# A change to a kernel

A Trainium2 kernel in raw Bass for eight cores. Each change is traced through the code before it is run; then its result is given, and at the end why.

## The inputs

From the reference program:

~~~python
kernel_name = 'mk_sandwich_d1_jaxref_1024_f1374e'
def setup_inputs(seed: int = 0):
    np.random.seed(seed)
    _w = jnp.asarray
    def _L0_attn_setup():
        import math
        import jax, jax.numpy as jnp
        import numpy as np
        D_MODEL = 1024
        N_HEADS = 16
        D_K = D_MODEL // N_HEADS
        EPS = 1e-06
        def _kernel_feats(data, P):
            norm = 1.0 / math.sqrt(math.sqrt(D_K))
            proj = jnp.einsum('bhnd,fd->bhnf', data * norm, P)
            return jax.nn.relu(proj) + 1e-06
        key = jax.random.key(seed)
        ks = jax.random.split(key, 10)
        B, N = (4, 8192)
        s = 1.0 / math.sqrt(D_MODEL)
        inp = {'x': jax.random.normal(ks[0], (B, N, D_MODEL), jnp.float32), 'Wq': jax.random.normal(ks[1], (D_MODEL, D_MODEL), jnp.float32) * s, 'bq': jnp.zeros((D_MODEL,), jnp.float32), 'Wk': jax.random.normal(ks[2], (D_MODEL, D_MODEL), jnp.float32) * s, 'bk': jnp.zeros((D_MODEL,), jnp.float32), 'Wv': jax.random.normal(ks[3], (D_MODEL, D_MODEL), jnp.float32) * s, 'bv': jnp.zeros((D_MODEL,), jnp.float32), 'Wo': jax.random.normal(ks[4], (D_MODEL, D_MODEL), jnp.float32) * s, 'bo': jnp.zeros((D_MODEL,), jnp.float32), 'P': jax.random.normal(ks[5], (D_K, D_K), jnp.float32)}
        return inp
    _L0_attn_in = _L0_attn_setup()
    def _L0_ffn_setup():
        import jax, jax.numpy as jnp
        import numpy as np
        MANT_BITS = 8
        _PWL_X = jnp.linspace(-4.0, 4.0, 33, dtype=jnp.float32)
        _PWL_Y = 0.5 * _PWL_X * (1.0 + jax.lax.erf(_PWL_X / jnp.sqrt(jnp.float32(2.0))))
        def float2fix(x, mantissa_bits):
            s = jnp.float32(2.0 ** mantissa_bits)
            q = jnp.round(x * s) / s
            return x + jax.lax.stop_gradient(q - x)
        def pwlin_gelu_basic(x, mantissa_bits_in, mantissa_bits_out):
            xq = float2fix(x, mantissa_bits_in)
            y = jnp.interp(xq, _PWL_X, _PWL_Y)
            y = jnp.where(xq > 4.0, xq, jnp.where(xq < -4.0, jnp.float32(0.0), y))
            return float2fix(y, mantissa_bits_out)
        key = jax.random.key(seed)
        k_x, k_w1, k_b1, k_w2, k_b2 = jax.random.split(key, 5)
        dim, ff_dim = (1024, 4096)
        B, S = (32, 512)
        sc1 = 1.0 / np.sqrt(dim)
        sc2 = 1.0 / np.sqrt(ff_dim)
        return {'x': jax.random.normal(k_x, (B, S, dim), dtype=jnp.float32), 'w1': jax.random.uniform(k_w1, (dim, ff_dim), jnp.float32, -sc1, sc1), 'b1': jax.random.uniform(k_b1, (ff_dim,), jnp.float32, -sc1, sc1), 'w2': jax.random.uniform(k_w2, (ff_dim, dim), jnp.float32, -sc2, sc2), 'b2': jax.random.uniform(k_b2, (dim,), jnp.float32, -sc2, sc2)}
    _L0_ffn_in = _L0_ffn_setup()
    _d = {
        "L0_attn_x": _L0_attn_in["x"],
        "L0_attn_Wq": _L0_attn_in["Wq"],
        "L0_attn_bq": _L0_attn_in["bq"],
        "L0_attn_Wk": _L0_attn_in["Wk"],
        "L0_attn_bk": _L0_attn_in["bk"],
        "L0_attn_Wv": _L0_attn_in["Wv"],
        "L0_attn_bv": _L0_attn_in["bv"],
        "L0_attn_Wo": _L0_attn_in["Wo"],
        "L0_attn_bo": _L0_attn_in["bo"],
        "L0_attn_P": _L0_attn_in["P"],
        "L0_ffn_w1": _L0_ffn_in["w1"],
        "L0_ffn_b1": _L0_ffn_in["b1"],
        "L0_ffn_w2": _L0_ffn_in["w2"],
        "L0_ffn_b2": _L0_ffn_in["b2"],
    }
    _x0 = _d["L0_attn_x"]
    _d["L0_attn_x"] = jax.random.normal(jax.random.fold_in(jax.random.key(seed), 1), (32, 2048, 1024), dtype=_x0.dtype)
    del _x0
    return _d
~~~

## The kernel

This version passes the check below. Parts that the changes do not touch are left out, as marked.

~~~python
import contextlib
import numpy as np
import ml_dtypes
import concourse.bass as bass
import concourse.mybir as mybir
from concourse.bass_utils import run_bass_kernel_spmd
F32 = mybir.dt.float32
BF16 = mybir.dt.bfloat16
I32 = mybir.dt.int32
AF = mybir.ActivationFunctionType
ALU = mybir.AluOpType
BFNP = ml_dtypes.bfloat16
B, N, D, H, DK, FF = 32, 2048, 1024, 16, 64, 4096
NCORES = 8
BCORE = B // NCORES
NT = BCORE * N // 128
NBLK = NT // 2
NQ = 8
LAG = 3
CNORM = float(DK ** -0.25)
EPS_LN = 1e-5
EPS_ATT = 1e-6
MAGIC = 49152.0
class Prog:
    ENGS = ("T", "V", "S", "G", "Y")
    def __init__(self, nc, es):
        self.nc, self.es = nc, es
        self.sem, self.count = {}, {}
        self.ops = {e: [] for e in self.ENGS}
        self.seen = {e: {} for e in self.ENGS}
        for e in ("T", "V", "S", "G"):
            self.semaphore(e)
    def semaphore(self, name):
        if name not in self.sem:
            self.sem[name] = self.es.enter_context(self.nc.semaphore("s_" + name))
            self.count[name] = 0
        return self.sem[name]
    def emit(self, eng, fn, waits, sig, step, own):
        sem = self.semaphore(sig) if sig else None
# ... lines 40 to 53 left out
        def run(h):
            for s, v in (todo[:-1] if own else todo):
                h.wait_ge(s, v)
            ins = fn(h)
            if own and todo:
                ins.wait_op(todo[-1][0], todo[-1][1], "sem-ge")
            if sem is not None:
                ins.then_inc(sem, step)
        self.ops[eng].append(run)
        return tok
    def V(self, fn, *waits, own=True):
        return self.emit("V", fn, waits, "V", 1, own)
    def S(self, fn, *waits, own=True):
        return self.emit("S", fn, waits, "S", 1, own)
    def G(self, fn, *waits):
        return self.emit("G", fn, waits, "G", 1, True)
    def T(self, fn, *waits, sig=False):
        return self.emit("T", fn, waits, "T" if sig else None, 1, False)
    def dma(self, eng, sig, out, in_, *waits):
        return self.emit(eng, lambda h: h.dma_start(out=out, in_=in_), waits, sig, 16, False)
    def done(self, eng, sig):
        n = self.count[sig]
        s = self.sem[sig]
        self.ops[eng].append(lambda h: h.wait_ge(s, n))
def build_program():
    nc = bass.Bass("TRN2", target_bir_lowering=False)
    def inp(name, shape, dt=F32):
        return nc.dram_tensor(name, shape, dt, kind="ExternalInput").ap()
# ... lines 82 to 99 left out
    yout = nc.dram_tensor("yout", [BCORE, N, D], F32, kind="ExternalOutput").ap()
    qscr = nc.dram_tensor("qscr", [NBLK, 128, 8, 256], BF16).ap()
    mscr = nc.dram_tensor("mscr", [BCORE, 128, 8 * D], BF16).ap()
    w2scr = nc.dram_tensor("w2scr", [128, 32 * D], BF16).ap()
    xtile = [xin[t // 16, (t % 16) * 128:(t % 16) * 128 + 128, :] for t in range(NT)]
    ytile = [yout[t // 16, (t % 16) * 128:(t % 16) * 128 + 128, :] for t in range(NT)]
    es = contextlib.ExitStack()
    with es:
        p = Prog(nc, es)
        base = 16512
        KB = 1024
        def sb(name, kb, cols, dt):
            off = base + int(kb * KB)
            return nc.alloc_sbuf_tensor_at(name, [128, cols], dt, offset=off, align_bytes=32)[:]
# ... lines 114 to 124 left out
        xr = [sb(f"xr{i}", k, D, F32) for i, k in enumerate((128, 132, 136, 140, 156, 160))]
# ... lines 126 to 149 left out
        rr = [sb(f"rr{i}", 112 + 4 * i, D, F32) for i in range(2)]
# ... lines 151 to 165 left out
        junk = sb("junk", 202.5, D, BF16)
# ... lines 167 to 172 left out
        st = sb("st", 206.75, 96, F32)
# ... lines 174 to 176 left out
        c_half, c_q, c_seg, c_mag = (cst[:, k:k + 1] for k in range(4))
        bk = [es.enter_context(nc.psum_tensor(f"bk{i}", [128, 512], F32)) for i in range(8)]
        bk = [b[:] for b in bk]
        psT = bk[4].bitcast(BF16)
        def chunks(ap, n=4):
            return ap.rearrange("p (c j) -> p c j", c=n)
# ... lines 183 to 185 left out
        def load_w(name, k, dst, src, *w):
            return p.dma("Y", f"{name}{k}", seg3(dst, 8)[:, 2 * k:2 * k + 2, :],
                         rows(src)[:, 2 * k:2 * k + 2, :], *w)
        def cast_w(k, dst, src, t_src):
            a, b = (slice((2 * k + i) * D, (2 * k + i + 1) * D) for i in range(2))
            return [p.V(lambda v: v.tensor_copy(out=dst[:, a], in_=src[:, a]), t_src),
                    p.S(lambda s: s.copy(out=dst[:, b], in_=src[:, b]), t_src)]
        for out, src in ((pbf, pbd_d), (idb, idb_d), (bqn, bq_d), (bkn, bk_d)):
            t_c0 = p.dma("Y", "c0", out, src)
        t_x[0] = p.dma("Y", "x0", xr[0], xtile[0])
        t_wk = [load_w("lk", k, wkf, wk_n) for k in range(4)]
        t_x[1] = p.dma("Y", "x1", xr[1], xtile[1])
        t_wv = [load_w("lv", k, wvf, wv_t) for k in range(4)]
        for t in range(2, 4):
            t_x[t] = p.dma("Y", f"x{t}", xr[t], xtile[t])
        t_one = p.V(lambda v: v.memset(one, 1.0))
        t_z = p.V(lambda v: v.memset(sel, 0.0))
        for col, val in ((c_half, -0.5), (c_q, 0.25), (c_seg, -31.5 / 64.0), (c_mag, MAGIC)):
# ... lines 204 to 212 left out
        def ln_stats(t):
            c = 12 * (t % 2)
            s6 = st[:, c:c + 12]
            a = p.V(lambda v: v.bn_stats(out=s6[:, 0:6], in_=xr[t % 4][:, 0:512]), t_x[t], t_mv.get(t - 2))
            b = p.V(lambda v: v.bn_stats(out=s6[:, 6:12], in_=xr[t % 4][:, 512:1024]))
            return b, s6
        def ln_aggr(t, b, s6):
            t_mv[t] = p.V(lambda v: v.bn_aggr(out=mv[:, 2 * t:2 * t + 2], in_=s6), b)
            ve = st[:, 24 + t % 4:25 + t % 4]
            g = p.G(lambda g: g.tensor_scalar(out=ve, in0=mv[:, 2 * t + 1:2 * t + 2], scalar1=1.0,
                                              scalar2=EPS_LN, op0=ALU.mult, op1=ALU.add),
                    t_mv[t], t_rs.get(t - 4))
            t_rs[t] = p.G(lambda g: g.tensor_tensor(out=rsA[:, t:t + 1], in0=ve, in1=c_half,
                                                    op=ALU.pow), g, t_cst)
        t_tp, t_te = {}, {}
        def ln_apply(t):
            t_xn[t] = p.V(lambda v: v.tensor_scalar(
                out=xn[t % 2], in0=xr[t % 4], scalar1=mv[:, 2 * t:2 * t + 1],
                scalar2=rsA[:, t:t + 1], op0=ALU.subtract, op1=ALU.mult),
                t_mv[t], t_rs[t], t_tp.get(t - 2))
        def load_x(t):
            t_x[t] = p.dma("Y", f"x{t % 4}", xr[t % 4], xtile[t], t_xn[t - 4])
        t_qmm = {}
        def ln_transpose(t, free):
            for c in range(8):
                tt = p.T(lambda e, c=c: e.transpose(psT[:, c * 128:c * 128 + 128],
                                                    in_=xn[t % 2][:, c * 128:c * 128 + 128],
                                                    identity=idb),
                         *((t_xn[t], free) if c == 0 else ()), sig=(c == 7))
            t_tp[t] = tt
        def ln_evac(t):
            q = (t % 4) * 128
            t_te[t] = p.V(lambda v: v.tensor_copy(out=xnT[(t // 4) % 2][:, :, q:q + 128],
                                                  in_=chunks(psT, 8)),
                          t_tp[t], t_qmm.get(t // 4 - 2))
        def ln_transpose_dma(t):
            q = (t % 4) * 128
            t_te[t] = p.emit("Y", lambda h: h.dma_start_transpose(
                out=xnT[(t // 4) % 2][:, :, q:q + 128], in_=xn[t % 2]),
                (t_xn[t], t_qmm.get(t // 4 - 2)), f"t{t % 2}", 16, False)
            t_tp[t] = t_te[t]
        t_fe = {}
        def fold(name, hf, src, dst, banks, t_src, ev):
            for d in range(8):
                n = hf * 8 + d
                i = banks[n % len(banks)]
                for c in range(4):
                    o = (hf * 4 + c) * D + d * 128
                    tt = p.T(lambda e, o=o, c=c, i=i: e.matmul(
                        bk[i][:, c * 128:c * 128 + 128], lhsT=src[:, o:o + 128], rhs=pbb,
                        start=(c == 0), stop=(c == 3)),
                        *((*t_src[4 * hf:4 * hf + 4], t_pbb, *t_free.get(i, ())) if c == 0 else ()),
                        sig=(c == 3))
                out = dst[:, d * D + hf * 512:d * D + hf * 512 + 512]
                if ev[n % len(ev)] == "S":
                    t_free[i] = [p.S(lambda s, out=out, i=i: s.copy(out=out, in_=bk[i]), tt)]
                else:
                    t_free[i] = [p.V(lambda v, out=out, i=i: v.tensor_copy(out=out, in_=bk[i]), tt)]
                t_fe[name] = [*t_fe.get(name, ())[-1:], *t_free[i]]
# ... lines 272 to 275 left out
        for c in range(8):
            t_bk = p.T(lambda e, c=c: e.matmul(bk[5 + c // 4][:, (c % 4) * 128:(c % 4) * 128 + 128],
                                               lhsT=bkx[:, c * 128:c * 128 + 128], rhs=pbf,
                                               start=True, stop=True),
                       *((t_bkx,) if c == 0 else ()), sig=(c == 7))
        t_bqe = p.V(lambda v: v.tensor_copy(out=bqn, in_=bk[7][:, 0:8]), t_bq)
        for hf in range(2):
            t_bkb = p.V(lambda v, hf=hf: v.tensor_scalar(
                out=bkb[:, hf * 512:hf * 512 + 512], in0=bk[5 + hf], scalar1=EPS_ATT, scalar2=None,
                op0=ALU.add), t_bk)
        ln_aggr(0, *ln_stats(0))
        ln_apply(0)
# ... lines 288 to 299 left out
        for out, src in ((b1s, b1_d), (mskb, mskb_d), (msk16, msk16_d.rearrange("p (c j) -> p c j", j=16))):
            t_c1 = p.dma("Y", "c1", out, src)
        t_sel = p.dma("Y", "c2", sel[0:48], sel_d, t_z)
        t_wq = [load_w("lq", k, wqf, wq_n, *t_wkc[2 * k:2 * k + 2]) for k in range(4)]
        def centre_bo(t_in):
            m = st[:, 90:91]
            r = p.V(lambda v: v.reduce_sum(out=m, in_=bot, axis=mybir.AxisListType.X), t_in)
            r = p.V(lambda v: v.tensor_scalar(out=m, in0=m, scalar1=-1.0 / D, scalar2=None,
                                              op0=ALU.mult), r)
            return p.V(lambda v: v.tensor_scalar(out=bot, in0=bot, scalar1=m, scalar2=None,
                                                 op0=ALU.add), r)
        t_ka, t_kf, t_ve, t_qe, t_kv, t_kve, t_qs = {}, {}, {}, {}, {}, {}, {}
        def k_proj(t):
            for hf in range(2):
                for d in range(8):
                    tt = p.T(lambda e, d=d, hf=hf: e.matmul(
                        bk[hf], lhsT=xnT[(t // 4) % 2][:, d, (t % 4) * 128:(t % 4) * 128 + 128],
                        rhs=wkp[:, d * D + hf * 512:d * D + hf * 512 + 512],
                        start=(d == 0), stop=(d == 7)),
                        *((t_te[t], *t_fe["k"], *t_free[hf]) if d == 0 else ()), sig=(d == 7))
                t_ka[(t, hf)] = p.V(lambda v, hf=hf: v.tensor_tensor(
                    out=kf[t % 2][:, hf * 512:hf * 512 + 512], in0=bk[hf],
                    in1=bkb[:, hf * 512:hf * 512 + 512], op=ALU.add),
                    tt, t_bkb, t_kv.get(t - 2))
                t_free[hf] = [t_ka[(t, hf)]]
        def k_floor(t):
            t_kf[t] = p.V(lambda v: v.tensor_scalar(out=kf[t % 2], in0=kf[t % 2], scalar1=EPS_ATT,
                                                    scalar2=None, op0=ALU.max), t_ka[(t, 1)])
        def v_proj(t):
            for hf in range(2):
                for d in range(8):
                    tt = p.T(lambda e, d=d, hf=hf: e.matmul(
                        bk[2 + hf], lhsT=xnT[(t // 4) % 2][:, d, (t % 4) * 128:(t % 4) * 128 + 128],
                        rhs=wv[:, d * D + hf * 512:d * D + hf * 512 + 512],
                        start=(d == 0), stop=(d == 7)),
                        *((t_te[t], *t_wvc, *t_free[2 + hf]) if d == 0 else ()), sig=(d == 7))
                t_ve[t] = p.S(lambda s, hf=hf: s.copy(out=vt[t % 2][:, hf * 4:hf * 4 + 4, 0:128],
                                                      in_=chunks(bk[2 + hf])), tt, t_kv.get(t - 2))
                t_free[2 + hf] = [t_ve[t]]
        def q_proj(b, c):
            n = b * 8 + c
            bi = c % 2
            for d in range(8):
                tt = p.T(lambda e, d=d: e.matmul(
                    bk[bi], lhsT=wqp[:, d * D + c * 128:d * D + c * 128 + 128],
                    rhs=xnT[b % 2][:, d, :], start=(d == 0), stop=(d == 7)),
                    *((t_te[4 * b + 3], *t_free[bi], *t_fe["q"]) if d == 0 else ()), sig=(d == 7))
            t_qmm[b] = tt
            t_qe[n] = p.S(lambda s: s.activation(out=qst[n % 4], in_=bk[bi], func=AF.Relu,
                                                 bias=bqn[:, c:c + 1]), tt, t_bqe, t_qs.get(n - 4))
            t_free[bi] = [t_qe[n]]
        def q_store(n):
            b, c = divmod(n, 8)
            t_qs[n] = p.dma("Y", f"q{n % 4}", qscr[2 * b:2 * b + 2, :, c, :].rearrange("b p j -> p b j"),
                            qst[n % 4].rearrange("p (b j) -> p b j", b=2), t_qe[n])
        def kv_acc(t):
            s, u = divmod(t, 16)
            for c in range(8):
                b = bk[5 + c // 3]
                o = (c % 3) * 129
                tt = p.T(lambda e, c=c, b=b, o=o: e.matmul(
                    b[:, o:o + 129], lhsT=kf[t % 2][:, c * 128:c * 128 + 128],
                    rhs=vt[t % 2][:, c, 0:129], start=(u == 0 and c % 3 == 0),
                    stop=(u == 15 and c in (2, 5, 7))),
                    *((t_kf[t], t_ve[t], t_cst, t_bkb, *t_kve.get(s - 1, ())) if c == 0 else ()),
                    sig=(c == 7))
            t_kv[t] = tt
        t_mk, t_ks, t_kt, t_ch, t_ms = {}, {}, {}, {}, {}
        def kv_out(s):
            t_kve[s] = []
            for i, n in enumerate((3, 3, 2)):
                t_kve[s].append(p.S(lambda e, i=i, n=n: e.copy(
                    out=kvs[:, 3 * i:3 * i + n, :],
                    in_=bk[5 + i][:, 0:129 * n].rearrange("p (c j) -> p c j", j=129)),
                    t_kv[16 * s + 15], t_mk.get(s - 1), t_bkb))
        def kv_mask(s):
            for c in range(8):
                tt = p.V(lambda v, c=c: v.scalar_tensor_tensor(
                    out=kvb[:, c, :], in0=bvb[:, c * 128:c * 128 + 128], scalar=kvs[:, c, 128:129],
                    in1=kvs[:, c, 0:128], op0=ALU.mult, op1=ALU.add),
                    *t_kve[s], t_kt.get(s - 1), t_c1, t_bvb)
            t_ks[s] = p.V(lambda v: v.tensor_tensor(
                out=ksz[s], in0=msk16, in1=kvs[:, :, 128:129].to_broadcast([128, 8, 16]),
                op=ALU.mult))
            t_mk[s] = p.V(lambda v: v.tensor_tensor(
                out=kvb, in0=kvb, in1=mskb.unsqueeze(1).to_broadcast([128, 8, 128]), op=ALU.mult), tt)
        def kv_transpose(s, free):
            for c in range(8):
                tt = p.T(lambda e, c=c: e.transpose(psT[:, c * 128:c * 128 + 128], in_=kvb[:, c, :],
                                                    identity=idb),
                         *((t_mk[s], free) if c == 0 else ()), sig=(c == 7))
            t_kt[s] = tt
            return p.V(lambda v: v.tensor_copy(out=kvT, in_=psT), tt, t_ms.get((s - 1, 7, "mm")))
        def k_const(s, free):
            for c in range(8):
                tt = p.T(lambda e, c=c: e.matmul(bk[4][0:16, 0:1], lhsT=ksz[s][:, c, :],
                                                 rhs=one[:, 0:1], start=(c == 0), stop=(c == 7)),
                         *((t_ks[s], free) if c == 0 else ()), sig=(c == 7))
            t_ch[s] = p.V(lambda v: v.tensor_scalar(
                out=chs[0:16, s:s + 1], in0=bk[4][0:16, 0:1], scalar1=EPS_ATT, scalar2=EPS_ATT,
                op0=ALU.mult, op1=ALU.add), tt)
            return t_ch[s]
        t_kte = {}
        t_mb = {}
        def m_chunk(s, c, banks, i):
            out = mst[i]
            te = []
            for hf in range(2):
                b = bk[banks[hf]]
                tt = p.T(lambda e, hf=hf, b=b: e.matmul(
                    b, lhsT=kvT[:, c * 128:c * 128 + 128],
                    rhs=wo[:, c * D + hf * 512:c * D + hf * 512 + 512], start=True, stop=True),
                    t_kte[s], *t_wo, *t_free[banks[hf]], sig=True)
                half = out[:, hf * 512:hf * 512 + 512]
                if hf:
                    te.append(p.V(lambda v, b=b, half=half: v.tensor_copy(out=half, in_=b), tt, t_mb.get(i)))
                else:
                    te.append(p.S(lambda e, b=b, half=half: e.copy(out=half, in_=b), tt, t_mb.get(i)))
                t_free[banks[hf]] = te[-1:]
            t_ms[(s, c, "mm")] = tt
            t_mb[i] = t_ms[(s, c, "st")] = p.dma("Y", f"m{i}", mscr[s, :, c * D:c * D + D], out, *te)
        t_wo = []
        def centre_wo(c):
            a = stwo[:, c * D:c * D + D]
            m = st[:, 80 + c:81 + c]
            r = p.V(lambda v: v.reduce_sum(out=m, in_=a, axis=mybir.AxisListType.X), t_wof[c // 2], t_fq)
            r = p.V(lambda v: v.tensor_scalar(out=m, in0=m, scalar1=-1.0 / D, scalar2=None,
                                              op0=ALU.mult), r)
            t_wo[:] = [p.V(lambda v: v.tensor_scalar(out=wo[:, c * D:c * D + D], in0=a, scalar1=m,
                                                     scalar2=None, op0=ALU.add), r)]
        FB = [bk[2], bk[3]]
        HB = [bk[6], bk[7]]
        ACC = [bk[0], bk[1], bk[4], bk[5]]
# ... lines 433 to 435 left out
        t_w1mm, t_k, t_y0, t_y1, t_seg, t_j, t_d, t_p, t_z, t_y = ({} for _ in range(10))
        t_w2mm, t_w2l, t_acc, t_dr, t_fr, t_fi, t_add, t_st, t_sd = ({} for _ in range(9))
        t_jk = {0: None}
        def load_q(J):
            w = t_o[(J - 2, 1)] if J >= 2 else (t_ka[(NT - 1, 1)], t_kv.get(NT - 1))[J]
            n = 8 * (J // 2)
            t_qf[J] = p.dma("Y", f"f{J % 2}", qf[J % 2], qscr[J], w, *(t_qs[n + c] for c in range(4, 8)))
        def load_x2(m, *t_w):
            w = t_add[m - 6] if m >= 6 else (t_xn[NT - 1] if m < 4 else t_qmm[15])
            t_x2l[m] = p.dma("Y", f"x{m % 6}", xr[m % 6], xtile[m], w, *t_w)
        def load_m(s, k):
            w = t_o[(8 * s - 1, 1)] if s else t_ka[(NT - 1, 1)]
            a = slice(2 * k * D, 2 * k * D + 2 * D)
            t_m.setdefault(s, []).append(p.dma("Y", f"msb{k}", msb[:, a], mscr[s][:, a], w,
                                               t_ms[(s, 2 * k, "st")], t_ms[(s, 2 * k + 1, "st")]))
        def load_w2(n, *w):
            o = (n % 16) * 2 * D
            t_w2l[n] = p.dma("Y", f"w{n % 6}", w2r[n % 6], w2scr[:, o:o + 2 * D], t_w2,
                             t_w2mm.get((n - 6) // 2), *w)
        def fr_den(J):
            s = J // 8
            for c in range(8):
                tt = p.T(lambda e, c=c: e.matmul(FB[0][0:16, 0:256], lhsT=ksz[s][:, c, :],
                                                 rhs=qf[J % 2][:, c, :], start=(c == 0), stop=(c == 7)),
                         *((t_qf[J], t_ks[s], *f_free[0]) if c == 0 else ()), sig=(c == 7))
            a = p.V(lambda v: v.tensor_scalar(out=rden[0:16], in0=FB[0][0:16, 0:256],
                                              scalar1=chs[0:16, s:s + 1], scalar2=None, op0=ALU.add),
                    tt, t_ch[s], t_hl.get(J - 1), t_zero)
            f_free[0] = [a]
            b = p.V(lambda v: v.reciprocal(out=rden[0:16], in_=rden[0:16]), a)
            h = p.V(lambda v: v.tensor_copy(out=hilo[0:16], in_=rden[0:16]), b, t_bc.get(J - 1))
            t_hl[J] = p.V(lambda v: v.tensor_tensor(out=hilo[32:48], in0=rden[0:16], in1=hilo[0:16],
                                                    op=ALU.subtract), h)
        def fr_bc(J, k):
            f = (k + 1) % 2
            for i in range(2):
                c = 2 * k + i
                tt = p.T(lambda e, c=c, i=i: e.matmul(
                    FB[f][:, i * 256:i * 256 + 256], lhsT=sel[:, c * 128:c * 128 + 128],
                    rhs=hilo, start=(i == 0), stop=(i == 1)),
                    *((t_hl[J], t_sel, *f_free[f]) if i == 0 else ()), sig=(i == 1))
            t_bc[J] = tt
            t_bc[(J, k)] = tt
        def fr_qn(J, k):
            f = (k + 1) % 2
            a = qf[J % 2][:, 2 * k:2 * k + 2, :]
            t_qn[J] = p.V(lambda v: v.scalar_tensor_tensor(
                out=a, in0=a, scalar=EPS_ATT, in1=chunks(FB[f], 2), op0=ALU.add, op1=ALU.mult),
                t_bc[(J, k)])
            f_free[f] = [t_qn[J]]
        def o_seed(J, s2):
            for hf in range(2):
                f_free[hf] = [p.S(lambda s, hf=hf: s.copy(out=FB[hf], in_=bot[:, hf * 512:hf * 512 + 512]),
                                  t_bo, *f_free[hf], own=False)]
        def acc_seed(j, n):
            hf = n % 2
            t_sd[(j, n)] = p.S(lambda s: s.copy(out=ACC[n], in_=b2t[:, hf * 512:hf * 512 + 512]),
                               t_b2, t_dr.get((j - 1, n)), *t_acc0, own=False)
        def fr_o(J, s2):
            for hf in range(2):
                b = FB[hf]
                for c in range(8):
                    tt = p.T(lambda e, c=c, b=b, hf=hf: e.matmul(
                        b, lhsT=qf[J % 2][:, c, s2 * 128:s2 * 128 + 128],
                        rhs=msb[:, c * D + hf * 512:c * D + hf * 512 + 512],
                        start=False, stop=(c == 7), skip_group_check=True),
                        *((t_qn[J], *t_m[J // 8], *f_free[hf]) if c == 0 else ()), sig=(c == 7))
                t_o[(J, s2, hf)] = tt
            t_o[(J, s2)] = tt
        def fr_sq(J, s2):
            o = 46 + 5 * s2
            col = lambda i: st[:, o + i:o + i + 1]
            for hf in range(2):
                a = p.S(lambda s, hf=hf: s.activation(out=junk[:, hf * 512:hf * 512 + 512], in_=FB[hf],
                                                      func=AF.Square, accum_out=col(hf)),
                        t_o[(J, s2, hf)], t_or.get((J - 1, s2)), t_jk[0], own=False)
            t_jk[0] = t_osq[(J, s2)] = a
            g = p.G(lambda g: g.tensor_tensor(out=col(2), in0=col(0), in1=col(1), op=ALU.add), a)
            g = p.G(lambda g: g.tensor_scalar(out=col(3), in0=col(2), scalar1=1.0 / D, scalar2=EPS_LN,
                                              op0=ALU.mult, op1=ALU.add), g)
            t_or[(J, s2)] = p.G(lambda g: g.tensor_tensor(out=col(4), in0=col(3), in1=c_half,
                                                          op=ALU.pow), g, t_x2.get((J - 1, s2)))
        def fr_x2(J, s2):
            m = 2 * J + s2
            r = st[:, 50 + 5 * s2:51 + 5 * s2]
            for hf in range(2):
                a = xr[m % 6][:, hf * 512:hf * 512 + 512]
                t = p.V(lambda v, a=a, hf=hf: v.scalar_tensor_tensor(
                    out=a, in0=FB[hf], scalar=r, in1=a, op0=ALU.mult, op1=ALU.add),
                    t_or[(J, s2)], t_x2l[m])
                f_free[hf] = [t]
            t_x2[(J, s2)] = t
        def fr_sq2(J, s2):
            m = 2 * J + s2
            o = 56 + 5 * s2
            col = lambda i: st[:, o + i:o + i + 1]
            mean = mv[:, 2 * m:2 * m + 1]
            a = p.S(lambda s: s.activation(out=junk, in_=xr[m % 6], func=AF.Square, accum_out=col(0)),
                    t_x2[(J, s2)], t_x2r.get((J - 1, s2)), t_jk[0], own=False)
            t_jk[0] = a
            b = p.G(lambda g: g.tensor_tensor(out=col(1), in0=mean, in1=mean, op=ALU.mult),
                    t_mv[m], t_x2r.get((J - 1, s2)))
            g = p.G(lambda g: g.tensor_scalar(out=col(2), in0=col(0), scalar1=1.0 / D, scalar2=EPS_LN,
                                              op0=ALU.mult, op1=ALU.add), a)
            g = p.G(lambda g: g.tensor_tensor(out=col(3), in0=col(2), in1=col(1), op=ALU.subtract), g)
            t_x2r[(J, s2)] = p.G(lambda g: g.tensor_tensor(out=col(4), in0=col(3), in1=c_half,
                                                           op=ALU.pow), g, t_xa.get((J - 1, s2)))
        def fr_xn(J, s2):
            m = 2 * J + s2
            mean, r = mv[:, 2 * m:2 * m + 1], st[:, 60 + 5 * s2:61 + 5 * s2]
            t_xa[(J, s2)] = p.V(lambda v: v.tensor_scalar(
                out=xn2, in0=xr[m % 6], scalar1=mean, scalar2=r, op0=ALU.subtract, op1=ALU.mult),
                t_x2r[(J, s2)], t_xt.get((J, 0) if s2 else (J - 1, 1)), t_tp[NT - 1])
        def fr_t(J, s2):
            b = FB[s2].bitcast(BF16)
            for c in range(8):
                tt = p.T(lambda e, c=c: e.transpose(b[:, c * 128:c * 128 + 128],
                                                    in_=xn2[:, c * 128:c * 128 + 128], identity=idb),
                         *((t_xa[(J, s2)], *f_free[s2]) if c == 0 else ()), sig=(c == 7))
            t_xt[(J, s2)] = tt
        def fr_te(J, s2):
            b = FB[s2].bitcast(BF16)
            t_xe[(J, s2)] = p.V(lambda v: v.tensor_copy(
                out=xnF[J % 2][:, :, s2 * 128:s2 * 128 + 128], in_=chunks(b, 8)),
                t_xt[(J, s2)], t_w1mm.get((8 * (J - 2) + 7, 1)), t_kv[NT - 1], t_mk[BCORE - 1])
            f_free[s2] = [t_xe[(J, s2)]]
        def fr_t_dma(J, s2):
            t_xt[(J, s2)] = t_xe[(J, s2)] = p.emit("Y", lambda h: h.dma_start_transpose(
                out=xnF[J % 2][:, :, s2 * 128:s2 * 128 + 128], in_=xn2),
                (t_xa[(J, s2)], t_w1mm.get((8 * (J - 2) + 7, 1)), t_kv[NT - 1], t_mk[BCORE - 1]),
                f"t{s2}", 16, False)
        def ff_w1(g, a):
            j, i = divmod(g, NQ)
            for sub in range(2):
                fc = 4 * i + 2 * a + sub
                for d in range(8):
                    tt = p.T(lambda e, d=d, fc=fc, sub=sub: e.matmul(
                        HB[a][:, sub * 256:sub * 256 + 256],
                        lhsT=w1[:, d * FF + fc * 128:d * FF + fc * 128 + 128], rhs=xnF[j % 2][:, d, :],
                        start=(sub == 0 and d == 0), stop=(sub == 1 and d == 7)),
                        *((t_xe[(j, 0)], t_xe[(j, 1)], t_w1, t_k.get((g - 1, a)), t_kve[BCORE - 1][2])
                          if sub == 0 and d == 0 else ()), sig=(sub == 1 and d == 7))
            t_w1mm[(g, a)] = tt
        def ff_k(g, a):
            i = g % NQ
            for sub in range(2):
                fc = 4 * i + 2 * a + sub
                o = a * 512 + sub * 256
                t_k[(g, a)] = p.S(lambda s, sub=sub, fc=fc, o=o: s.activation(
                    out=kbuf[g % 2][:, o:o + 256], in_=HB[a][:, sub * 256:sub * 256 + 256],
                    func=AF.Identity, scale=256.0, bias=b1s[:, fc:fc + 1]),
                    t_w1mm[(g, a)], t_j.get(g - 2), t_seg.get(g - 2), t_b1s, t_lastm)
        def ff_seg(g):
            t_seg[g] = p.S(lambda s: s.activation(out=segb, in_=kbuf[g % 2], func=AF.Identity,
                                                  scale=1.0 / 64.0, bias=c_seg),
                           t_k[(g, 1)], t_y1.get(g - 1), *t_lastq)
        def ff_y01(g):
            t_y0[g] = p.S(lambda s: s.activation(out=y0b[g % 2], in_=segb, func=AF.Gelu, scale=0.25),
                          t_seg[g], t_z.get(g - 2), t_qmm[15])
            t_y1[g] = p.S(lambda s: s.activation(out=y1b, in_=segb, func=AF.Gelu, scale=0.25,
                                                 bias=c_q), t_p.get(g - 1))
        def ff_j(g):
            t_j[g] = p.V(lambda v: v.tensor_scalar(out=jbi, in0=kbuf[g % 2], scalar1=63,
                                                   scalar2=None, op0=ALU.bitwise_and),
                         t_k[(g, 1)], t_y.get(g - 1), t_qmm[15])
        def ff_d(g):
            t_d[g] = p.V(lambda v: v.tensor_tensor(out=y1b, in0=y1b, in1=y0b[g % 2],
                                                   op=ALU.subtract), t_y1[g])
        def ff_p(g):
            t_p[g] = p.V(lambda v: v.tensor_tensor(out=jbf, in0=jbi, in1=y1b,
                                                   op=ALU.mult), t_d[g], t_j[g])
        def ff_z(g):
            t_z[g] = p.V(lambda v: v.scalar_tensor_tensor(out=jbf, in0=jbf,
                                                          scalar=1.0 / 64.0, in1=y0b[g % 2],
                                                          op0=ALU.mult, op1=ALU.add), t_p[g])
        def ff_y(g):
            t_y[g] = p.V(lambda v: v.tensor_scalar(out=yb[g % 3], in0=jbf, scalar1=MAGIC,
                                                   scalar2=MAGIC, op0=ALU.add, op1=ALU.subtract),
                         t_z[g], t_w2mm.get(g - 3), t_kt[BCORE - 1])
        def ff_w2(q):
            j, i = divmod(q, NQ)
            for n in range(4):
                s2, hf = divmod(n, 2)
                for f in range(4):
                    pr = 2 * q + f // 2
                    tt = p.T(lambda e, f=f, pr=pr, n=n, s2=s2, hf=hf: e.matmul(
                        ACC[n], lhsT=yb[q % 3][:, f * 256 + s2 * 128:f * 256 + s2 * 128 + 128],
                        rhs=w2r[pr % 6][:, (f % 2) * D + hf * 512:(f % 2) * D + hf * 512 + 512],
                        start=False, stop=(i == 7 and f == 3), skip_group_check=True),
                        t_y[q], t_w2l[pr], t_sd[(j, n)], sig=(f == 3 and (n == 3 or i == 7)))
                t_acc[(q, n)] = tt
            t_w2mm[q] = tt
        def fi_drain(j, n):
            s2, hf = divmod(n, 2)
            o = 28 + 9 * s2
            t_dr[(j, n)] = p.V(lambda v: v.scalar_tensor_tensor(
                out=rr[s2][:, hf * 512:hf * 512 + 512], in0=ACC[n], scalar=MAGIC,
                in1=c_mag.to_broadcast([128, 512]), op0=ALU.add, op1=ALU.subtract,
                accum_out=st[:, o + hf:o + hf + 1]),
                t_acc[(8 * j + 7, n)], t_st.get((j - 1, s2)), t_fr.get((j - 1, s2)), own=False)
        def fi_stat(j, s2):
            o = 28 + 9 * s2
            col = lambda i: st[:, o + i:o + i + 1]
            a = p.S(lambda s: s.activation(out=junk, in_=rr[s2], func=AF.Square, accum_out=col(2)),
                    t_dr[(j, 2 * s2 + 1)], t_fr.get((j - 1, s2)), t_jk[0], own=False)
            t_jk[0] = a
            g = p.G(lambda g: g.tensor_tensor(out=col(3), in0=col(0), in1=col(1), op=ALU.add),
                    t_dr[(j, 2 * s2 + 1)], t_fi.get((j - 1, s2)))
            g = p.G(lambda g: g.tensor_scalar(out=col(4), in0=col(3), scalar1=-1.0 / D, scalar2=0.0,
                                              op0=ALU.mult, op1=ALU.add), g)
            g = p.G(lambda g: g.tensor_tensor(out=col(5), in0=col(4), in1=col(4), op=ALU.mult), g)
            h = p.G(lambda g: g.tensor_scalar(out=col(6), in0=col(2), scalar1=1.0 / D, scalar2=EPS_LN,
                                              op0=ALU.mult, op1=ALU.add), a)
            g = p.G(lambda g: g.tensor_tensor(out=col(6), in0=col(6), in1=col(5), op=ALU.subtract), g, h)
            g = p.G(lambda g: g.tensor_tensor(out=col(7), in0=col(6), in1=c_half, op=ALU.pow), g)
            t_fr[(j, s2)] = p.G(lambda g: g.tensor_tensor(out=col(8), in0=col(4), in1=col(7),
                                                          op=ALU.mult), g)
        def fi_norm(j, s2):
            o = 28 + 9 * s2
            t_fi[(j, s2)] = p.S(lambda s: s.activation(
                out=rr[s2], in_=rr[s2], func=AF.Identity, scale=st[:, o + 7:o + 8],
                bias=st[:, o + 8:o + 9]), t_fr[(j, s2)])
        def fi_add(j, s2):
            m = 2 * j + s2
            t_add[m] = p.V(lambda v: v.tensor_tensor(out=rr[s2], in0=rr[s2], in1=xr[m % 6], op=ALU.add),
                           t_fi[(j, s2)])
        def fi_store(j, s2):
            m = 2 * j + s2
            t_st[(j, s2)] = p.dma("Y", f"o{s2}", ytile[m], rr[s2], t_add[m])
        t_wof = {}
        for t in range(NT):
            if t == 0:
                k_proj(0)
                ln_transpose(1, t_te[0])
                ln_evac(1)
                t_wvc = cast_w(0, wv, wvf, t_wv[0])
                t_wvc += cast_w(1, wv, wvf, t_wv[1])
                k_proj(1)
                for k in (2, 3):
                    t_wvc += cast_w(k, wv, wvf, t_wv[k])
                v_proj(0)
                k_floor(0)
                k_floor(1)
                for n in (2, 3):
                    ln_aggr(n, *ln_stats(n))
                for n in (2, 3):
                    ln_apply(n)
                ln_transpose(2, t_te[1])
                ln_evac(2)
                ln_aggr(4, *ln_stats(4))
                load_x(6)
                load_x(7)
                continue
            if t > 1:
                k_proj(t)
                k_floor(t)
            if t == NT - 1:
                t_bo = centre_bo(p.dma("Y", "c4", bot, bo_d.to_broadcast([128, D]), t_qmm[14]))
                load_q(0)
                for k in range(4):
                    load_m(0, k)
            v_proj(t)
            if t == 3:
                t_wqc = [x for k in range(4) for x in cast_w(k, stq, wqf, t_wq[k])]
                for hf in range(2):
                    t_fq = fold("q", hf, stq, wqp, (0, 1, 2, 3), t_wqc, "VS")
            if t == 6:
                t_b1s = p.V(lambda v: v.tensor_scalar(out=b1s, in0=b1s, scalar1=256.0, scalar2=None,
                                                      op0=ALU.mult), t_c1)
            if t == 3:
                t_bvb = p.dma("Y", "c4", bvb, bvb_d)
            if 4 <= t < 8:
                t_wof[t - 4] = load_w("wo", t - 4, stwo, wo_t, *t_wvc)
            s, u = divmod(t, 16)
            s -= 1
# ... lines 711 to 741 left out
            if 16 <= t < 48:
                i, k = divmod(t - 16, 4)
                t_w1 = p.dma("G", "gw1", w1[:, i * FF + k * D:i * FF + k * D + D],
                             w1_d[i * 128:i * 128 + 128, k * D:k * D + D], t_fq, t_fk, *t_wo, *t_wqc)
            if 20 <= t < 52:
                i = t - 20
                t_w2 = p.dma("G", "gw2", w2scr[:, i * D:i * D + D], w2_d[i * 128:i * 128 + 128, :])
        s = BCORE - 1
        n = 8 * (NT // 4 - 1)
        def last_q(c):
            q_proj(NT // 4 - 1, c)
            q_store(n + c)
# ... lines 754 to 798 left out
        fr_te(0, 1)
        t_mend = [t_ms[(s, c, "st")] for c in range(2, 8)]
        t_lastm = t_ms[(s, 7, "mm")]
        t_lastq = [t_qs[8 * 16 - 4 + i] for i in range(4)]
        t_acc0 = [*t_free[0], *t_free[1], *t_free[4], *t_free[5]]
        t_b2 = p.dma("Y", "c3", b2t, b2_d.to_broadcast([128, D]), t_qmm[15])
        for n in range(4, 6):
            load_w2(n, t_lastm, *t_mend, t_mk[s], t_qe[127])
# ... lines 807 to 809 left out
        for g in range(NBLK * NQ + LAG):
            j, i = divmod(g, NQ)
            J = j + 1
            front = J < NBLK
            last = j - 1 if j >= 1 else None
            if front and i == 7 and J + 1 < NBLK:
                load_x2(2 * J + 2)
                load_x2(2 * J + 3)
            if front and i == 4:
                fr_x2(J, 0)
            if g < NBLK * NQ:
                ff_w1(g, 0)
                ff_w1(g, 1)
            if 1 <= g <= NBLK * NQ:
                ff_y01(g - 1)
            if i == (3 if j else 2) and j < NBLK:
                for n in range(4):
                    acc_seed(j, n)
            if g < NBLK * NQ:
                ff_k(g, 0)
            if last is not None and i == 3:
                fi_stat(last, 0)
            if last is not None and i == 4:
                fi_stat(last, 1)
            if front and i == 5:
                fr_sq(J, 1)
            if last is not None and i == 5:
                fi_norm(last, 1)
            if g < NBLK * NQ:
                ff_k(g, 1)
            if front and i == 4:
                o_seed(J, 1)
            if g < NBLK * NQ:
                ff_seg(g)
            if front and i == 2:
                o_seed(J, 0)
            if front and i == 1:
                fr_bc(J, 0)
                fr_bc(J, 1)
            if front and i == 3:
                fr_o(J, 0)
            if 1 <= g <= NBLK * NQ:
                ff_d(g - 1)
            if 1 <= g <= NBLK * NQ:
                ff_p(g - 1)
            if front and i == 1:
                fr_qn(J, 0)
                fr_qn(J, 1)
            if front and i == 5:
                fr_xn(J, 0)
                fr_t_dma(J, 0)
                fr_x2(J, 1)
            if front and i == 6:
                fr_xn(J, 1)
                fr_t_dma(J, 1)
            if last is not None and i == 5:
                fi_add(last, 0)
                fi_store(last, 0)
            if last is not None and i == 6:
                fi_add(last, 1)
                fi_store(last, 1)
            if 1 <= g <= NBLK * NQ:
                ff_z(g - 1)
                ff_y(g - 1)
            if g < NBLK * NQ:
                ff_j(g)
            if front and i == 0:
                fr_den(J)
            if i >= 5 and (J + 1) % 8 == 0 and J + 1 < NBLK:
                load_m((J + 1) // 8, i - 5)
            if i == 0 and J % 8 == 0 and J < NBLK:
                load_m(J // 8, 3)
            if g >= LAG:
                q = g - LAG
                ff_w2(q)
                for n in (2 * q + 6, 2 * q + 7):
                    if n < 16 * NBLK:
                        load_w2(n)
                if q % NQ == NQ - 1:
                    for n in range(4):
                        fi_drain(q // NQ, n)
            if front and i == 1:
                for k in (2, 3):
                    fr_bc(J, k)
                    fr_qn(J, k)
            if front and i == 3:
                fr_sq(J, 0)
            if front and i == 4:
                fr_sq2(J, 0)
                fr_o(J, 1)
            if last is not None and i == 4:
                fi_norm(last, 0)
            if front and i == 5:
                fr_sq2(J, 1)
                if J + 1 < NBLK:
                    load_q(J + 1)
        for s2 in range(2):
            fi_stat(NBLK - 1, s2)
            fi_norm(NBLK - 1, s2)
            fi_add(NBLK - 1, s2)
            fi_store(NBLK - 1, s2)
        p.done("Y", "o0")
        p.done("Y", "o1")
        block = es.enter_context(nc.Block())
        @block.tensor
        def _(h):
            for f in p.ops["T"]:
                f(h)
        @block.vector
        def _(h):
            for f in p.ops["V"]:
                f(h)
        @block.scalar
        def _(h):
            for f in p.ops["S"]:
                f(h)
        @block.gpsimd
        def _(h):
            for f in p.ops["G"]:
                f(h)
        @block.sync
        def _(h):
            for f in p.ops["Y"]:
                f(h)
    return nc
def _host_inputs(inputs):
    f32 = np.float32
    asc = np.ascontiguousarray
    get = lambda n: np.asarray(inputs[n], f32)
    P_ = get("L0_attn_P")
    pbd = np.zeros((128, 128), f32)
    pbd[0:64, 0:64] = P_.T
    pbd[64:128, 64:128] = P_.T
    sel = np.zeros((48, D), f32)
    for h in range(16):
        sel[h, h * 64:h * 64 + 64] = 1.0
        sel[32 + h, h * 64:h * 64 + 64] = 1.0
    mskb = np.zeros((128, 128), f32)
    mskb[0:64, 0:64] = 1.0
    mskb[64:128, 64:128] = 1.0
    msk16 = np.zeros((128, 8, 16), f32)
    for c in range(8):
        msk16[0:64, c, 2 * c] = 1.0
        msk16[64:128, c, 2 * c + 1] = 1.0
    col = lambda a, n: asc(a.reshape(n, 128).T)
    common = {
        "wq_n": asc(get("L0_attn_Wq")), "wk_n": asc(get("L0_attn_Wk")),
        "wv_t": asc(get("L0_attn_Wv").T), "wo_t": asc(get("L0_attn_Wo").T),
        "w1_d": asc(get("L0_ffn_w1")), "w2_d": asc(get("L0_ffn_w2")),
        "pbd_d": pbd,
        "bk_d": col(get("L0_attn_bk"), 8),
        "bq_d": col(get("L0_attn_bq"), 8),
        "bvb_d": asc(np.broadcast_to(get("L0_attn_bv").reshape(1, D), (128, D))),
        "b1_d": col(get("L0_ffn_b1"), 32),
        "bo_d": asc(get("L0_attn_bo").reshape(1, D)),
        "b2_d": asc(get("L0_ffn_b2").reshape(1, D)),
# ... lines 966 to 972 left out
def kernel(**inputs):
    in_maps = _host_inputs(inputs)
    nc = build_program()
    res = run_bass_kernel_spmd(nc, in_maps, core_ids=list(range(NCORES)))
    return np.concatenate([np.asarray(r["yout"]) for r in res.results], axis=0)
~~~

## The check

Each version is built for the chip and then run in the instruction-level simulator with its race detector on. The run must end, and the outputs must be finite and agree with the reference within bounds. A version can fail by a data race, a semaphore race, a deadlock, NaN or inf, wrong values, a read of memory that it has not written, or a refusal by the build. The simulator fills memory that was never written with NaN and refuses most reads of bytes that still belong to an earlier tile.

## Change 1, to the kernel above

~~~diff
--- before.py
+++ after.py
@@ -612,9 +612,9 @@
             t_y[g] = p.V(lambda v: v.tensor_scalar(out=yb[g % 3], in0=jbf, scalar1=MAGIC,
                                                    scalar2=MAGIC, op0=ALU.add, op1=ALU.subtract),
                          t_z[g], t_w2mm.get(g - 3), t_kt[BCORE - 1])
-        def ff_w2(q):
+        def ff_w2(q, ns=range(4)):
             j, i = divmod(q, NQ)
-            for n in range(4):
+            for n in ns:
                 s2, hf = divmod(n, 2)
                 for f in range(4):
                     pr = 2 * q + f // 2
@@ -662,6 +662,35 @@
         def fi_store(j, s2):
             m = 2 * j + s2
             t_st[(j, s2)] = p.dma("Y", f"o{s2}", ytile[m], rr[s2], t_add[m])
+        def fi_last(s2):
+            j = NBLK - 1
+            o = 28 + 9 * s2
+            col = lambda i: st[:, o + i:o + i + 1]
+            half = lambda a, hf: a[:, hf * 512:hf * 512 + 512]
+            for hf in range(2):
+                fi_drain(j, 2 * s2 + hf)
+                a = p.S(lambda s, hf=hf: s.activation(out=half(junk, hf), in_=half(rr[s2], hf),
+                                                      func=AF.Square, accum_out=col(2 + hf)),
+                        t_dr[(j, 2 * s2 + hf)], t_fr.get((j - 1, s2)), t_jk[0], own=False)
+                t_jk[0] = a
+            d = p.V(lambda v: v.tensor_scalar(out=col(4), in0=col(0), scalar1=col(1), scalar2=-1.0 / D,
+                                              op0=ALU.add, op1=ALU.mult), t_fi.get((j - 1, s2)))
+            d = p.V(lambda v: v.tensor_scalar(out=col(5), in0=col(4), scalar1=col(4), scalar2=-EPS_LN,
+                                              op0=ALU.mult, op1=ALU.add), d)
+            d = p.V(lambda v: v.tensor_scalar(out=col(6), in0=col(2), scalar1=col(3), scalar2=1.0 / D,
+                                              op0=ALU.add, op1=ALU.mult), a, d)
+            d = p.V(lambda v: v.tensor_tensor(out=col(6), in0=col(6), in1=col(5), op=ALU.subtract), d)
+            g = p.G(lambda g: g.tensor_tensor(out=col(7), in0=col(6), in1=c_half, op=ALU.pow), d)
+            t_fr[(j, s2)] = p.V(lambda v: v.tensor_tensor(out=col(8), in0=col(4), in1=col(7),
+                                                          op=ALU.mult), g)
+            for hf in range(2):
+                n = p.S(lambda s, hf=hf: s.activation(
+                    out=half(rr[s2], hf), in_=half(rr[s2], hf), func=AF.Identity, scale=col(7),
+                    bias=col(8)), t_fr[(j, s2)])
+                a = p.V(lambda v, hf=hf: v.tensor_tensor(
+                    out=half(rr[s2], hf), in0=half(rr[s2], hf), in1=half(xr[(2 * j + s2) % 6], hf),
+                    op=ALU.add), n)
+                p.dma("Y", f"o{s2}", half(ytile[2 * j + s2], hf), half(rr[s2], hf), a)
         t_wof = {}
         for t in range(NT):
             if t == 0:
@@ -881,11 +910,21 @@
                 load_m(J // 8, 3)
             if g >= LAG:
                 q = g - LAG
-                ff_w2(q)
+                if q < NBLK * NQ - 2:
+                    ff_w2(q, range(4) if q < NBLK * NQ - 3 else range(2))
+                elif q == NBLK * NQ - 2:
+                    ff_w2(q, range(2))
+                    ff_w2(q - 1, range(2, 4))
+                else:
+                    ff_w2(q, range(2))
+                    fi_last(0)
+                    ff_w2(q - 1, range(2, 4))
+                    ff_w2(q, range(2, 4))
+                    fi_last(1)
                 for n in (2 * q + 6, 2 * q + 7):
                     if n < 16 * NBLK:
                         load_w2(n)
-                if q % NQ == NQ - 1:
+                if q % NQ == NQ - 1 and j < NBLK:
                     for n in range(4):
                         fi_drain(q // NQ, n)
             if front and i == 1:
@@ -903,11 +942,6 @@
                 fr_sq2(J, 1)
                 if J + 1 < NBLK:
                     load_q(J + 1)
-        for s2 in range(2):
-            fi_stat(NBLK - 1, s2)
-            fi_norm(NBLK - 1, s2)
-            fi_add(NBLK - 1, s2)
-            fi_store(NBLK - 1, s2)
         p.done("Y", "o0")
         p.done("Y", "o1")
         block = es.enter_context(nc.Block())
~~~

### Trace

1. Hunks.
- `ff_w2(q, ns=range(4))`: the accumulator loop may cover part of `ACC = [bk0, bk1, bk4, bk5]`.
- New `fi_last(s2)`: drains, half-width Squares, statistics mostly on Vector, half-width normalise, add and store. It touches `rr[s2]`, `st` columns 28+9·s2 onward, `junk`, `xr` and semaphores `o0`/`o1`.
- Main loop: the last three q are split. `fi_drain` is gated by `j < NBLK`.
- The final `fi_stat/fi_norm/fi_add/fi_store` loop is removed.

2. Loop numbers. NT = 64, NBLK = 32 and NBLK·NQ = 256, so g runs 0..258 and q = g − 3.
- q ≤ 252: all four n.
- q = 253 (g = 256): n = 0,1.
- q = 254 (g = 257): n = 0,1, then 253 with n = 2,3.
- q = 255 (g = 258): n = 0,1; `fi_last(0)`; 254 with n = 2,3; 255 with n = 2,3; `fi_last(1)`.

Every (q,n) occurs once. Each bank receives 253, 254, 255 in that order, and `stop` falls on the last f of q = 255. All `start=False`, so no bits are cleared between them.

3. Do partial calls break tokens? `sig=(f == 3 and (n == 3 or i == 7))`. For q = 253 (i = 5) and 254 (i = 6), n = 0,1 give no signal, so `t_w2mm[253]` briefly holds an unsignalled token. Its readers would be `ff_y(256)` and `load_w2` with (n−6)//2 = 253, i.e. n = 512 and 513. Neither exists: `ff_y` stops at 255 and loads at n < 512. For q = 255, i = 7 signals each n, so `t_acc[(255,n)]` is real.

4. Are delayed operands still intact? `ff_w2(253, 2..3)` reads `yb[1]` and `w2r` slots 506%6 = 2 and 507%6 = 3. The last `yb` writes are 253→1, 254→2, 255→0. The write at 255 waits `t_w2mm[252]`, whose call was complete. The last loads, n = 510 and 511, are issued at q = 252 into slots 0 and 1, whose old users 504 and 505 belong to q = 252. Nothing overwrites slots 2..5 afterward. Seeds `t_sd[(31,n)]` come at g = 251, after the drains of block 30 at g = 250.

5. Does the gate remove a needed drain? Block 30 ends at q = 247, g = 250, j = 31, which is below 32, so it drains. Among the q that end a block only q = 255 has j = 32, and `fi_last` calls `fi_drain(31, n)` for all four n. `last = 31` occurs only with i = 0,1,2, so no in-loop final stage handles block 31 as well.

6. PSUM conflict? `fi_drain(31,0)` reads bk0 after `t_acc[(255,0)]` while TensorE may write bk1, bk4 or bk5. No later matmul writes bk0, and none writes bk1 after (255,1). The banks differ in every overlap. The Skill page on PSUM makes collisions a matter of bank and quadrant, so these accesses are separate.

7. Cycle? TensorE's remaining work waits only on `t_y`, `t_w2l` and `t_sd`, all emitted earlier, never on `fi_last`. Vector work in `fi_last(0)` waits on TensorE tokens signalled before it, then on S and G. In `fi_last(1)` it waits on (255,2) and (255,3). No loop forms.

8. Squares. Half hf of `rr[s2]` waits on `t_dr[(31, 2*s2+hf)]`. Destinations are col(2) and col(3). Col(3) used to belong to GpSimd, whose block-30 reads precede `t_fr[(30,s2)]`, which is waited. `junk` writes are chained by `t_jk[0]`.

9. Statistics arithmetic. col4 = −(sum)/D; col5 = mean² − EPS; col6 = (s0+s1)/D − col5 = var + EPS; col7 = col6^−0.5; col8 = −mean·rstd. This matches the old formula, including the sign. Pointer scalar1 with immediate scalar2 is already a mixture of ordinary per-partition and constant scalars, all fp32. The columns stay within 28..45, below the 46 used by `fr_sq`.

10. Same-engine read after write. The first `d` reads col(0) and col(1), written by the two Vector drains' `accum_out`, with explicit wait only `t_fi.get((j - 1, s2))`. The old consumer ran on GpSimd and named `t_dr[(j, 2*s2+1)]`. The Skill page on VectorE says its DRAIN does not make a same-engine read of a [P,1] statistic safe without a semaphore. Does anything supply one?

The middle of `emit` is left out. Printed: `for s, v in (todo[:-1] if own else todo)` and then `ins.wait_op(todo[-1]...)` when `own`. The last entry is treated specially only under `own`, a flag off for TensorE (not every instruction signals) and for DMA (the sync queue has no own counter). The flag is also off for `o_seed`, `acc_seed`, `fi_drain` and the Squares, and `t_jk[0]`, a Scalar token guarding `junk`, appears only in those `own=False` calls. That pattern fits `own` appending a wait on the engine's own semaphore. If so, this `d` waits for both drains. It also fits, less well, a mere choice of where the wait sits; explicit same-engine tokens elsewhere, such as `b` in `ln_aggr`, would then be essential. The printed lines do not prove either, so this remains the open risk.

11. The rest of the chain. `col(5)` to `col(8)` pass `d` or `g` explicitly. `col(6)` also names `a`, whose Scalar count covers both Squares. `t_fr` waits on G; col(4) is older than the Vector token G waited for. Normalise halves wait on `t_fr`, which follows the Squares through `a`. Each add waits on its own normalise.

12. WAR on `rr` and old statistics. `fi_drain` waits `t_st[(30,s2)]` and `t_fr[(30,s2)]`. Block 30's normalise, which reads col(7) and col(8), is waited through `t_fi`.

13. Residual rows. m = 62 and 63 give `xr[2]` and `xr[3]`. `fr_x2(31, ·)` wrote them in block 30's period and no load for m ≥ 64 exists. The index matches `fi_add`.

14. Stores. Two DMAs of 512 columns per s2 share `o{s2}` and go to disjoint columns. No instruction waits on an intermediate value; `p.done` waits the full final count, covering both. The previous store on that semaphore landed before the drain began.

15. Removed code. The old tail's waits on `t_dr`, `t_fr` and `t_fi` reappear in steps 8, 11 and 12, except the explicit `t_dr` discussed in step 10.

16. Weighing. Split order, operand lifetimes, banks, arithmetic and store counts close. The riskiest new access is the Vector read of col(0)/col(1) straight after `accum_out`. Its best support is the `own` handling in `run`, with `t_jk` confined to `own=False` calls. The forecast leans to a pass; if that support fails, a data race on those columns comes first.

Verdict before the run: it passes the check (chance of passing: 77 in 100).

### Result

The version failed with a data race.

~~~text
RaceCondition: Single-core race (core 0)
READ(st_128) without proper synchronization with prior op WRITE(st_128) which is DVE instruction #2524, but this READ is only synchronized with DVE instructions through #2523.
Prior Instruction I-23317 : DVE TensorScalarPtr out=[dt.float32@rr0_100_set:[[1024, 128], [1, 512]], dt.float32@st_128_set+28:[[96, 128], [1, 1]]] in=[dt.float32@bk0_set:[[512, 128], [1, 512]], 49152, dt.float32@cst_131_set+3:[[8, 128], [0, 512]]] op0=AluOpType.add reverse0=False op1=AluOpType.subtract reverse1=False apply_transpose=False is_tensor_scalar_addr=False is_scalar_tensor_tensor=True is_tensor_tensor_scan=False negate_second_output=False  update:S[s_V]++1
Current Instruction I-23320 : DVE TensorScalarPtr out=[dt.float32@st_128_set+32:[[96, 128], [1, 1]]] in=[dt.float32@st_128_set+28:[[96, 128], [1, 1]], dt.float32@st_128_set+29:[[96, 128], [1, 1]], -0.0009765625] op0=AluOpType.add reverse0=False op1=AluOpType.mult reverse1=False apply_transpose=False is_tensor_scalar_addr=False is_scalar_tensor_tensor=False is_tensor_tensor_scan=False negate_second_output=False  update:S[s_V]++1
~~~

## Trying a fix

Step 10 found this fault. I-23317 is drain (31, 0), DVE #2524, writing `st` column 28 from `bk0`; I-23320 is the first `d`, reading columns 28 and 29 without a printed wait. It is synchronized only through #2523, so it needs `t_dr[(j, 2 * s2 + 1)]`, which follows both drains.

~~~diff
--- before.py
+++ after.py
@@ -675,5 +675,6 @@
                 t_jk[0] = a
             d = p.V(lambda v: v.tensor_scalar(out=col(4), in0=col(0), scalar1=col(1), scalar2=-1.0 / D,
-                                              op0=ALU.add, op1=ALU.mult), t_fi.get((j - 1, s2)))
+                                              op0=ALU.add, op1=ALU.mult),
+                    t_dr[(j, 2 * s2 + 1)], t_fi.get((j - 1, s2)))
             d = p.V(lambda v: v.tensor_scalar(out=col(5), in0=col(4), scalar1=col(4), scalar2=-EPS_LN,
                                               op0=ALU.mult, op1=ALU.add), d)
~~~

The second drain's token counts the first drain too, so both statistic columns are complete before `d` reads them. The later reads in `fi_last` already name `d`, `g`, `a` or `t_fr`. The wait points backward to an instruction that needs only earlier TensorE work, so no cycle arises. A second fault hidden in the split accumulation or the half stores is the remaining, small risk. Chance of passing: 90 in 100.

The patched version passed the check.

The run confirms that the second drain's token closes the race and that no other fault stops the check; the patched version was not run on a chip. This is a cure: it adds one missing wait and keeps the split tail. The forecast has two slips. The drain does not need "only earlier TensorE work": it also waits for `t_st.get((j - 1, s2))` and `t_fr.get((j - 1, s2))`. The final adds name `n`.

## Why change 1 failed

The deciding rule is the checker's: a Vector read of a Vector result needs a wait that covers the write, or an explicit drain between them. The Trainium skill's VectorE page supports it: with no semaphore, a [P,1] statistic used as the next operation's scalar was read stale in every trial. That was measured with `tensor_reduce`; here `col(1)` has the same role, so a chip would likely be harmed (not run).

In the passing kernel the reader was a GpSimd add in `fi_stat`, protected by the second drain's token.

The trace in hindsight. Step 10 found the exact read and its missing token and cited the right hardware rule. It left open whether `own` appends a wait on the engine's own latest count, and the forecast leaned on that, on the evidence that `t_jk[0]` appears only in `own=False` calls. The message refutes it for this operation.

The printed code pointed the other way. Vector operations that read a Vector result with no other engine in between name its token: `k_floor` names `t_ka[(t, 1)]`, `centre_bo` passes `r`, `ff_p` names `t_d[g]`, `ff_z` names `t_p[g]`. Inside `fi_last` the later Vector statistics pass `d`, or `g`, whose operation itself waited for `d`; only the first has no token that leads to the Vector results it reads. The step saw that such tokens might be essential and did not compare these sites.

Step 15 recorded that the explicit `t_dr` wait had gone and left it to step 10, and step 16 turned an unproved reading into a pass. The counts in steps 2, 4 and 5 hold on recount.

To carry over. When a statistic's consumer moves from another engine onto the engine that produced it, check that the producer's token moves with it, above all where the value comes from an `accum_out` just before. Compare with how sibling same-engine reads name their tokens before crediting a helper with an implicit wait.
